# A change to a kernel

A Trainium2 kernel in raw Bass. Each change is traced through the code before it is run; then its result is given, and at the end why.

## The inputs

The reference program's inputs, by name, type and shape:

~~~text
x: float32 [8, 512, 256]
itok_B_0_8: int32 [8]
condB_tauraws: float32 [8]
cond_256: float32 [8, 64]
condB_bn2: float32 [8]
cond_1024: float32 [8, 256]
L0_cond_W1: float32 [10, 256, 64]
L0_cond_b1: float32 [10, 64]
L0_cond_W2: float32 [10, 64, 256]
L0_cond_b2: float32 [10, 256]
L0_cond_gamma: float32 [10, 256]
L0_cond_beta: float32 [10, 256]
L0_ffn_Wg: float32 [8, 256]
L0_ffn_W1: float32 [8, 256, 1024]
L0_ffn_b1: float32 [8, 1024]
L0_ffn_W2: float32 [8, 1024, 256]
L0_ffn_b2: float32 [8, 256]
L1_cond_tau_ctx: float32 []
L1_cond_Wg: float32 [256, 512]
L1_cond_bg: float32 [256]
L1_cond_Wn1: float32 [64, 256]
L1_cond_bn1: float32 [64]
L1_cond_Wsoma: float32 [256, 256]
L1_cond_bsoma: float32 [256]
L1_cond_Wtemp: float32 [256, 256]
L1_cond_btemp: float32 [256]
L1_cond_Wout: float32 [256, 256]
L1_cond_gamma: float32 [256]
L1_cond_beta: float32 [256]
L1_ffn_router_w: float32 [64, 256]
L1_ffn_w_gate: float32 [64, 256, 192]
L1_ffn_w_up: float32 [64, 256, 192]
L1_ffn_w_down: float32 [64, 192, 256]
L1_ffn_ws_gate_up: float32 [256, 384]
L1_ffn_ws_down: float32 [192, 256]
~~~

## The kernel

This version passes the check below. Parts that the changes do not touch are left out, as marked.

~~~python
from contextlib import ExitStack
import concourse.bass as bass
from concourse import mybir
F32 = mybir.dt.float32
F32R = mybir.dt.float32r
BF16 = mybir.dt.bfloat16
I32 = mybir.dt.int32
U32 = mybir.dt.uint32
ALU = mybir.AluOpType
ACT = mybir.ActivationFunctionType
AX = mybir.AxisListType
P = 128
B, S, H = 8, 512, 256
TOK = B * S
CT = H // P
# ... lines 16 to 19 left out
D = 8
HD = D // 2
DRIVES, TRACES = 3, 3
HN = H // 4
# ... lines 24 to 30 stand in the diff
def level(m, per=1):
    return (m + 1 + CREDIT) * per
def wait_moved(eng, sem, m, per):
    if not isinstance(m, int) or m >= 0:
        eng.wait_ge(sem, (m + 1) * per)
def settle(eng, tally):
    eng.sem_inc(tally, 1)
def build(nc, t):
    ctx = ExitStack()
    credited = []
    def sb(name, shape, dt=F32):
        return ctx.enter_context(nc.sbuf_tensor(name, shape, dt))
    def sem(name, per=1):
        s = ctx.enter_context(nc.semaphore(name))
        if per:
            credited.append((s, per))
        return s
    out = t["out"]
    x_rows = t["x"].rearrange("b s h -> (b s) h")
    n0_rows = nc.dram_tensor("n0_rows", (TOK, H), F32, kind="Internal").ap()
    x1_rows = nc.dram_tensor("x1_rows", (TOK, H), F32, kind="Internal").ap()
    m_rows = nc.dram_tensor("m_rows", (2, D * S), F32, kind="Internal").ap()
    odd_rows = nc.dram_tensor("odd_rows", (TOK + P, H), F32, kind="Internal").ap()
    z_rows = nc.dram_tensor("z_rows", (TOK + P, ZW), F32, kind="Internal").ap()
    with ctx:
        ident = sb("ident", [P, P])
# ... lines 57 to 60 left out
        tri = sb("tri", [P, P], BF16)
        before = sb("before", [NT, NT], BF16)
# ... lines 63 to 69 stand in the diff
        b1_0 = sb("b1_0", [P, E0, FT0])
        wg1 = sb("wg1", [P, 2 * CT, H])
# ... lines 72 to 74 left out
        wn1 = sb("wn1", [P, CT, HN])
        wn2 = sb("wn2", [HN, D])
        router = sb("router", [P, CT, E1])
# ... lines 78 to 83 left out
        bn1 = sb("bn1", [HN, 1])
        bn2_h = sb("bn2_h", [D, 1])
        gam1 = sb("gam1", [P, CT])
        bet1 = sb("bet1", [P, CT])
        tau = sb("tau", [P, D + 1])
        alpha = sb("alpha", [P, D + 1])
        blend = sb("blend", [P, CT, D])
# ... lines 91 to 97 left out
        def sb(name, shape, dt=F32):
            return ctx_of[0].enter_context(nc.sbuf_tensor(name, shape, dt))
# ... lines 100 to 143 left out
        ctx_of[0] = outer
        SLOT = CT * S
# ... lines 146 to 165 stand in the diff
        rstd1 = sb("rstd_b", [P, TT])
        shift1 = sb("shift_b", [P, TT])
        zrow = sb("zrow", [P, TT, ZW])
        zT = sb("zT", [P, CT, S])
        top8 = sb("top8", [P, TT, 8])
        rep = sb("rep", [P, TT, E1])
        neg = sb("neg", [P, TT, E1])
        mask = sb("mask", [P, TT, E1])
        ex = sb("ex", [P, TT, E1])
# ... lines 175 to 189 left out
        cmp = sb("cmp", [P, 4, P])
        pos = sb("pos", [P, 4])
# ... lines 192 to 202 stand in the diff
        hrow = [sb(f"hrow{p}", [P, FF1]) for p in range(2)]
        hidT = [sb(f"hidT{p}", [P, 2, P]) for p in range(2)]
        ys = [sb(f"ys{i}", [P, H]) for i in range(4)]
        share = [sb(f"share{i}", [P, 1]) for i in range(4)]
        bank = ctx.enter_context(nc.psum_tensor("bank", [P, 8, 512], F32))
# ... lines 208 to 211 left out
        decay = bank[:, 7, 0:D + 1]
        def h1_bank(n):
# ... lines 214 to 219 stand in the diff
        LAST = slice(P - FR, P)
        assert FR == P - FR
        loaded0 = sem("loaded0", 0)
        loaded1 = sem("loaded1", 0)
        x1_set = sem("x1_set", 0)
        z_dummy = sem("z_dummy", 0)
        zeros_set = sem("zeros_set", 0)
        ident_set = sem("ident_set", 0)
        consts = sem("consts", 0)
        tally = sem("tally", 0)
        prep1 = sem("prep1", 0)
        prep1a = sem("prep1a", 0)
        N_CONST0 = 2
        a_x = [sem(f"a_x{p}", 16) for p in range(2)]
        a_in = [sem(f"a_in{p}", 16 * 6) for p in range(2)]
        a_stored = [sem(f"a_stored{p}", 16) for p in range(2)]
        a_xTm, a_xT, a_hm, a_h, a_ad, a_y, a_mv, a_rstd, a_nrm, a_nT, a_yT, a_lgm, a_lg = (
            sem("a_" + n) for n in ("xTm", "xT", "hm", "h", "ad", "y", "mv", "rstd", "nrm", "nT", "yT", "lgm", "lg"))
        credits = [len(credited)]
        k_sub, k_exp, k_prob, k_pT, k_sel, k_idx, k_lists, k_rev, k_tab = (
            sem("k_" + n, 0) for n in ("sub", "exp", "prob", "pT", "sel", "idx", "lists", "rev", "tab"))
        b_w1, b_w2 = sem("b_w1", 16), sem("b_w2", 32)
        b_w1h, b_w1l, b_w2h, b_w2l = sem("b_w1h"), sem("b_w1l"), sem("b_w2h"), sem("b_w2l")
        b_hi, b_lo, b_xraw = sem("b_hi"), sem("b_lo"), sem("b_xraw")
        b_got = [sem(f"b_got{p}", 0) for p in range(2)]
        b_put = [sem(f"b_put{p}", 0) for p in range(2)]
        b_take, b_place = sem("b_take"), sem("b_place")
        b_T, b_exT, b_hm, b_h, b_o, b_oa, b_out = (
            sem("b_" + n) for n in ("T", "exT", "hm", "h", "o", "oa", "out"))
        credits.append(len(credited))
        c_m8, c_t8, c_mod, c_gb, c_scan, c_add = (sem("c_" + n) for n in ("m8", "t8", "mod", "gb", "scan", "add"))
        c_no = sem("c_no", TT)
        c_mst = sem("c_mst", 16)
        c_mdl = [sem(f"c_mdl{n}", 16) for n in range(2)]
        c_pad, e_pad = sem("c_pad", 0), sem("e_pad", 0)
        c_in = [sem(f"c_in{p}", 16) for p in range(2)]
        c_xr, c_zst, c_ost = sem("c_xr", 16), sem("c_zst", 16), sem("c_ost", 16)
        (c_Tm, c_x1T, c_ctx, c_wgm, c_wgt, c_gat, c_h1m, c_h1, c_som, c_so, c_u,
         c_tem, c_gt, c_pr, c_om, c_mv, c_rs, c_zm, c_zT, c_lgm, c_neg, c_ex, c_top, c_zr,
         c_bm, c_bt, c_hsB, c_am, c_at, c_hsA, c_dm, c_fin) = (
            sem("c_" + n) for n in (
                "Tm", "x1T", "ctx", "wgm", "wgt", "gat", "h1m", "h1", "som", "so", "u",
# ... lines 262 to 269 stand in the diff
            sem("e_" + n) for n in ("ms", "R", "Rc", "B", "S", "G", "slot", "T", "xT", "gu", "sg", "h", "hT", "hc", "d", "ys"))
        block = ctx.enter_context(nc.Block())
# ... lines 272 to 283 left out
        def added(b, d):
            return level((D - 1) * b + d - 1)
# ... lines 286 to 290 left out
        def _(sp):
            def a_load(b):
                h, p = divmod(b, 2)
                sp.wait_ge(a_y, level(b - 2))
                lang = sp.value_load(t["ids"][0:1, b:b + 1], min_val=0, max_val=LANGS - 1)
                sp.dma_start(xt[p][:, :, :], x_rows[b * S:(b + 1) * S, :].rearrange("(t p) c -> p t c", p=P)).then_inc(a_x[p], 16)
                sp.dma_start(w1c[p][:, :, :], t["aW1"].rearrange("l (c p) a -> l p c a", p=P)[bass.ds(lang, 1), :, :, :].rearrange("l p c a -> (l p) c a")).then_inc(a_in[p], 16)
                sp.dma_start(w2c[p][0:AD, :], t["aW2"][bass.ds(lang, 1), :, :].rearrange("l a c -> (l a) c")).then_inc(a_in[p], 16)
                sp.dma_start(w2c[p][AD:AD + 1, :], t["ab2"][bass.ds(lang, 1), :]).then_inc(a_in[p], 16)
                sp.dma_start(b1c[p][:, :], t["ab1"][bass.ds(lang, 1), :].rearrange("l a -> a l")).then_inc(a_in[p], 16)
                sp.dma_start(gam0[:, b, :], t["agam"][bass.ds(lang, 1), :, :].rearrange("l p c -> (l p) c")).then_inc(a_in[p], 16)
                sp.dma_start(bet0[:, b, :], t["abet"][bass.ds(lang, 1), :, :].rearrange("l p c -> (l p) c")).then_inc(a_in[p], 16)
            for b in range(B):
                a_load(b)
            def b_load(g, last):
                for q in range(2):
                    e = 2 * g + q
                    sp.wait_ge(b_w1l, level(e - 1))
                    sp.dma_start(w1s[:, :].rearrange("p (c f) -> p c f", c=CT), t["fW1"].rearrange("e (c p) f -> e p c f", p=P)[bass.ds(e, 1), :, :, :].rearrange("e p c f -> (e p) c f")).then_inc(b_w1, 16)
                    sp.wait_ge(b_w2l, level(e - 1))
                    sp.wait_ge(b_oa, level(2 * (e - 2) + 1))
                    sp.dma_start(w2s[:, :].rearrange("p (f c) -> p f c", c=H), t["fW2"].rearrange("e (f p) c -> e p f c", p=P)[bass.ds(e, 1), :, :, :].rearrange("e p f c -> (e p) f c")).then_inc(b_w2, 16)
                    sp.dma_start(b2r[q][:, :], t["fb2"][bass.ds(e, 1), :].to_broadcast([P, H])).then_inc(b_w2, 16)
            ffn(sp, b_load)
            wait_moved(sp, b_put[0], E0 - 1, 64)
            def c_load(n):
                sp.wait_ge(c_Tm, level(n - 2))
# ... lines 318 to 326 stand in the diff
                if b == 0 and n == 1:
                    sp.wait_ge(b_oa, level(2 * E0 - 1))
                sp.dma_start(md[n].rearrange("p d s -> p (d s)"), m_rows[b % 2:b % 2 + 1, n * HD * S:(n + 1) * HD * S].to_broadcast([P, HD * S])).then_inc(c_mdl[n], 16)
# ... lines 330 to 334 left out
            def row_in(q):
                sp.wait_ge(c_fin, level(q - 1))
                sp.dma_start(xr[:, :, :], x1_rows[q * S:(q + 1) * S, :].rearrange("(t p) c -> p t c", p=P)).then_inc(c_xr, 16)
            def z_store(q):
                sp.wait_ge(c_no, level(q, TT))
                sp.wait_ge(c_zr, level(q))
                sp.dma_start(z_rows[q * S:(q + 1) * S, :].rearrange("(t p) c -> p t c", p=P), zrow[:, :, :]).then_inc(c_zst, 16)
            def row_store(q):
                sp.wait_ge(c_fin, level(q))
                sp.dma_start(out[q * S:(q + 1) * S, :].rearrange("(t p) c -> p t c", p=P), ost[:, :, :]).then_inc(c_ost, 16)
            def c_step(b):
                if b > -1 and on(b + 2):
# ... lines 347 to 363 stand in the diff
                if on(b - 2) and b != B:
                    z_store(b - 2)
                if ahead(b + 1):
# ... lines 367 to 372 stand in the diff
            sp.wait_ge(e_sum, 16)
        @block.gpsimd
        def _(pool):
            G = nc.gpsimd
            G.memset(ident[:, :], 0.0)
            pool.drain()
            G.memset(hT[AD:AD + 1, :], 1.0)
            pool.drain()
            G.affine_select(out=ident[:, :], in_=ident[:, :], compare_op=ALU.not_equal, fill=1.0, base=0,
                            pattern=[[-1, P]], channel_multiplier=1)
            pool.drain().then_inc(ident_set, 1)
            G.memset(ws_db[0:P - FR, :], 0.0)
            pool.drain()
            G.memset(tri[:, :], 1.0)
            pool.drain()
            G.memset(before[:, :], 1.0)
            pool.drain()
            G.memset(mhalf[:, :], -0.5)
            pool.drain()
            G.iota(iota_f[:, :], [[1, P]], base=0, channel_multiplier=0, allow_small_or_imprecise_dtypes=True)
# ... lines 393 to 416 left out
            def a_pow(b):
# ... lines 418 to 422 left out
                G.tensor_tensor(rstd[p][:, :], veps[:, :], mhalf[:, :], ALU.pow).then_inc(a_rstd, 1)
# ... lines 424 to 426 left out
            for first in (True, False):
# ... lines 428 to 430 left out
                G.tensor_tensor(lo[0][:, :], src[:, :], hi[0][:, :].bitcast(F32), ALU.subtract).then_inc(split, 1)
# ... lines 432 to 435 left out
            def b_gather(g, r):
# ... lines 437 to 439 left out
                G.tensor_copy(take[p][:, :], idxT[:, 4 * p:4 * p + 4, bass.ds(e, 1)].rearrange("p b e -> p (b e)")).then_inc(b_take, 1)
# ... lines 441 to 445 left out
            def b_put_index(g, r):
# ... lines 447 to 450 left out
                G.tensor_copy(put[p][:, :], idxT[:, 4 * p:4 * p + 4, bass.ds(e, 1)].rearrange("p b e -> p (b e)")).then_inc(b_place, 1)
# ... lines 452 to 461 left out
            def rstd_of(q):
# ... lines 463 to 469 left out
                G.tensor_tensor(shift1[:, :], shift1[:, :], rstd1[:, :], ALU.mult).then_inc(c_rs, 1)
            def drive_of(b, d):
                n = D * b + d
                if d % HD == 0:
                    pool.wait_ge(c_mdl[d // HD], level(b, 16))
                pool.wait_ge(c_gb, level(n))
                pool.wait_ge(c_scan, level(n - DRIVES))
                G.tensor_tensor(drive[n % DRIVES], gb[d % 2],
                                md[d // HD][:, d % HD, :].unsqueeze(1).to_broadcast([P, CT, S]), ALU.mult).then_inc(c_u, 1)
            def add_trace(b, d):
                pool.wait_ge(c_scan, level(D * b + d))
# ... lines 481 to 483 left out
                G.tensor_tensor(acc[b % 2][:, :, :], acc[b % 2][:, :, :], trace[((D - 1) * b + d - 1) % TRACES], ALU.add).then_inc(c_add, 1)
# ... lines 485 to 495 left out
            def step(b):
# ... lines 497 to 523 left out
                    drive_of(b, 5)
                if on(b):
# ... lines 526 to 532 stand in the diff
                drive_of(0, 0)
                b_put_index(E0 // 2 - 1, 3)
# ... lines 535 to 540 left out
                G.memset(hsB[0:P - FR, :], 0.0).then_inc(c_pad, 1)
            conditioning(front_only, step)
# ... lines 543 to 551 stand in the diff
                pool.wait_ge(e_ys, level(e))
# ... lines 553 to 566 stand in the diff
                           odd_rows[0:TOK, :].rearrange("(a r) c -> a (r c)", a=P),
                           accum_op=ALU.add, max_dma_last_dim=8192).then_inc(e_sum, 16)
        @block.scalar
        def _(act):
            A = nc.scalar
# ... lines 572 to 574 left out
            def a_xT_out(b):
                act.wait_ge(a_xTm, level(b))
                act.wait_ge(a_hm, level(b - 1))
                A.activation(xT[:, :, :], two(0), ACT.Copy).then_inc(a_xT, 1)
            def a_front(b):
                act.wait_ge(a_hm, level(b))
                act.wait_ge(a_ad, level(b - 1))
                A.activation(hT[0:AD, :], bank[0:AD, 2, :], ACT.Relu, bias=b1c[b % 2][:, :]).then_inc(a_h, 1)
            def a_back(b):
                act.wait_ge(a_nT, level(b))
                act.wait_ge(a_lgm, level(b - 1))
                for c in range(CT):
                    o = A.activation(yT[:, c, :], bank[:, 5 + c, :], ACT.Identity,
                                     bias=bet0[:, b, c:c + 1], scale=gam0[:, b, c:c + 1])
# ... lines 589 to 603 left out
            act.dma_start(x1_rows.rearrange("(a r) c -> a (r c)", a=P), x_rows.rearrange("(a r) c -> a (r c)", a=P)).then_inc(x1_set, 16)
            act.wait_ge(zeros_set, 1)
# ... lines 606 to 612 stand in the diff
            for first in (True, False):
                src, dst, came, split = ((w1s, w1_hi, b_w1, b_w1h) if first else (w2s, w2_hi, b_w2, b_w2h))
                act.wait_ge(came, level(0, 16 if first else 32))
                for n in range(4):
                    A.activation(dst[0][:, n * 512:(n + 1) * 512], src[:, n * 512:(n + 1) * 512], ACT.Copy).then_inc(split, 1)
            n = 0
            for dst, src in (
# ... lines 620 to 624 left out
                    (wn2[:, :], t["cWn2T"]),
# ... lines 626 to 630 left out
                    (ws_db[LAST, :], t["wsd"][P:FF1, :]),
# ... lines 632 to 644 left out
            WC = CT * FF0 // 4
# ... lines 646 to 653 left out
            def b_group(g, last):
                for r in range(4):
                    s, e, p, q = 4 * g + r, 2 * g + (r >> 1), r & 1, r >> 1
                    act.wait_ge(b_o, level(s - 1))
                    for f in range(FT0 + 1):
                        if f < FT0:
# ... lines 660 to 662 left out
                            A.activation(h1_raw[f % 4][:, :], bank[:, 2 + f % 4, :], ACT.Gelu_apprx_tanh,
                                         bias=b1_0[:, bass.ds(e, 1), f]).then_inc(b_h, 1)
                        if f:
                            act.wait_ge(b_h, level(8 * s + f - 1))
                            A.activation(h1_hi[:, f - 1, :], h1_raw[(f - 1) % 4][:, :], ACT.Copy).then_inc(b_hi, 1)
# ... lines 668 to 673 left out
            A.activation(blend[:, :, :], blend[:, :, :], ACT.Exp)
            act.drain().then_inc(prep1, 1)
            def weighted(b, d):
# ... lines 677 to 679 left out
                act.wait_ge(c_u, level(D * b + d - 2))
                for c in range(CT):
                    o = A.activation(gb[d % 2][:, c, :], gated2[b % 2][:, c, :], ACT.Copy, scale=blend[:, c, d:d + 1])
                o.then_inc(c_gb, 1)
            def x1T_out(n):
# ... lines 685 to 687 left out
                A.activation(x1T[:, :, :], two(4), ACT.Copy).then_inc(c_x1T, 1)
            def wg_out(n):
                act.wait_ge(c_wgm, level(n))
                for c in range(CT):
                    o = A.activation(bank[:, 2 + c, :], bank[:, 2 + c, :], ACT.Tanh, bias=bg_h[:, c:c + 1], scale=0.5)
                o.then_inc(c_wgt, 1)
# ... lines 694 to 709 stand in the diff
                for c in range(CT):
                    o = A.activation(soma[n % 2][:, c, :], bank[:, 2 + c, :], ACT.Gelu, bias=bsoma[:, c:c + 1])
                o.then_inc(c_so, 1)
            def gate_out(q):
                act.wait_ge(c_tem, level(q))
                for c in range(CT):
                    o = A.activation(bank[:, 4 + c, :], bank[:, 4 + c, :], ACT.Tanh, bias=btemp_h[:, c:c + 1], scale=0.5)
                o.then_inc(c_gt, 1)
            def normalise(q):
# ... lines 719 to 721 left out
                for j in range(TT):
                    A.activation(zrow[:, j, 0:H], rows4(0)[:, j, :], ACT.Identity, bias=shift1[:, j:j + 1],
                                 scale=rstd1[:, j:j + 1]).then_inc(c_no, 1)
            def z_out(q):
                act.wait_ge(c_zm, level(q))
                act.wait_ge(c_am, level(q - 1))
                for c in range(CT):
                    o = A.activation(zT[:, c, :], bank[:, z_bank(q) + c, :], ACT.Identity, bias=bet1[:, c:c + 1],
                                     scale=gam1[:, c:c + 1])
                o.then_inc(c_zT, 1)
            def shared_b_out(q):
                act.wait_ge(c_bm, level(q))
                act.wait_ge(c_hsB, level(q - 1))
                A.activation(sgB[:, :], bank[0:FR, 2, :], ACT.Tanh, scale=0.5).then_inc(c_bt, 1)
            def exponentials(q):
                act.wait_ge(c_neg, level(q))
                act.wait_ge(c_zr, level(q - 1))
                A.activation(ex[:, :, :], neg[:, :, :], ACT.Exp).then_inc(c_ex, 1)
            def shared_out(q):
                act.wait_ge(c_am, level(q))
                A.activation(sgA[:, :], bank[:, 2, :], ACT.Tanh, scale=0.5).then_inc(c_at, 1)
# ... lines 743 to 806 left out
            def silu(e):
                act.wait_ge(e_gu, level(e))
                act.wait_ge(e_h, level(e - 2))
                A.activation(sg1[e % 2][:, :], bank[:, 4 + e % 2, 0:FF1], ACT.Silu).then_inc(e_sg, 1)
            def hidden_out(e):
                act.wait_ge(e_hT, level(e))
                act.wait_ge(e_d, level(e - 2))
                A.activation(hidT[e % 2][:, :, :].rearrange("p k c -> p (k c)"), bank[:, 6 + e % 2, 0:2 * P],
                             ACT.Copy).then_inc(e_hc, 1)
            def rows_out(e):
                act.wait_ge(e_d, level(e))
                wait_moved(act, e_put[e % 2], e // 2 - 2, 16)
                A.activation(ys[e % 4][:, :], bank[:, 6 + e % 2, H:2 * H], ACT.Copy).then_inc(e_ys, 1)
            for e in range(E1 + 2):
                if e < E1:
                    silu(e)
                if 0 < e <= E1:
                    hidden_out(e - 1)
                if e >= 2:
                    rows_out(e - 2)
        @block.vector
# ... lines 828 to 834 stand in the diff
                V.tensor_tensor(y[p][:, :, :], rows4(3), xt[p][:, :, :], ALU.add).then_inc(a_y, 1)
                dve.drain()
# ... lines 837 to 914 left out
            WC = CT * FF0 // 4
            def w_lo(e, q, first, n):
# ... lines 917 to 919 left out
                at = slice(n * WC, (n + 1) * WC)
# ... lines 921 to 982 left out
            def scan_unit(b, d):
                dve.wait_ge(c_u, level(D * b + d))
# ... lines 985 to 987 left out
                else:
                    n = (D - 1) * b + d - 1
                    dve.wait_ge(c_add, level(n - TRACES))
# ... lines 991 to 995 left out
            def add_trace(b, d):
                dve.wait_ge(c_scan, level(D * b + d))
# ... lines 998 to 1000 left out
                V.tensor_tensor(acc[b % 2][:, :, :], acc[b % 2][:, :, :], trace[((D - 1) * b + d - 1) % TRACES], ALU.add).then_inc(c_add, 1)
# ... lines 1002 to 1008 left out
            def gate_in(n):
                dve.wait_ge(c_wgt, level(n))
                dve.wait_ge(c_gb, level(D * (n - 2) + D - 1))
                V.scalar_tensor_tensor(gated2[n % 2], two(2), 1.0, x1T, ALU.add,
                                       ALU.mult).then_inc(c_gat, 1)
            def gate_soma(q):
                dve.wait_ge(c_gt, level(q))
                dve.wait_ge(c_so, level(q))
                dve.wait_ge(c_om, level(q - 1))
                V.scalar_tensor_tensor(prodT[:, :, :], two(4), 1.0, soma[q % 2][:, :, :], ALU.add,
                                       ALU.mult).then_inc(c_pr, 1)
            def stats(q):
                dve.wait_ge(c_om, level(q))
# ... lines 1022 to 1029 left out
            def to_exponents():
                V.tensor_tensor(neg[:, :, :], lgp, top8[:, :, 0:1].to_broadcast([P, TT, E1]), ALU.subtract).then_inc(c_neg, 1)
# ... lines 1032 to 1050 left out
            def shared_b(q):
# ... lines 1052 to 1055 left out
                V.tensor_tensor(hsB[LAST, :], hsB[LAST, :], bank[LAST, 2, :], ALU.mult).then_inc(c_hsB, 1)
# ... lines 1057 to 1077 left out
            def prep(k, part):
                if part == 0:
                    dve.wait_ge(e_R, level(k - 1))
                    V.tensor_copy(mstat[:, :, :], mask_all[:, bass.ds(4 * k, 4), :]).then_inc(e_ms, 1)
                elif part == 1:
                    dve.wait_ge(e_R, level(k))
                    dve.wait_ge(e_G, level(k - 1))
                    V.tensor_copy(Rx[:, :, 0:P], bank[0:NT, prep_bank(k), :].rearrange("p (i s) -> p i s", i=4)).then_inc(e_Rc, 1)
                elif part == 2:
                    dve.wait_ge(e_B, level(k))
                    V.tensor_copy(Bf[:, :], bank[0:NT, prep_bank(k) + 1, 508:512])
                    dve.drain()
                    V.tensor_tensor(Bn[:, :], Bf[:, :], Rx[:, :, P - 1], ALU.add)
                    V.tensor_copy(Rx[:, :, P], Bf[:, :])
                    dve.drain()
                    slot_no = iota_f[0:NT, :].unsqueeze(1).to_broadcast([NT, 4, P])
                    V.tensor_tensor(ge[:, :, :], slot_no, Bf[:, :].unsqueeze(2).to_broadcast([NT, 4, P]), ALU.is_ge)
                    V.tensor_tensor(lt[:, :, :], slot_no, Bn[:, :].unsqueeze(2).to_broadcast([NT, 4, P]), ALU.is_lt)
                    dve.drain()
                    V.tensor_tensor(sel[:, :, :], ge[:, :, :], lt[:, :, :], ALU.mult).then_inc(e_S, 1)
                else:
                    grp = rows4(prep_bank(k))
                    dve.wait_ge(e_G, level(k))
                    V.tensor_copy(meta[:, :, :], grp[:, :, P:P + 3])
                    dve.drain()
                    V.tensor_scalar(cb[:, :], meta[:, :, 0], -1.0, iota_p[:, :], ALU.mult, ALU.add)
                    dve.drain()
                    V.tensor_tensor(cmp[:, :, 0:P - 1], grp[:, :, 0:P - 1], cb[:, :].unsqueeze(2).to_broadcast([P, 4, P - 1]), ALU.is_le)
                    dve.drain()
                    V.tensor_reduce(pos[:, :], cmp[:, :, 0:P - 1], AX.X, ALU.add)
                    dve.drain()
                    V.scalar_tensor_tensor(slot_f[:, :], pos[:, :], dummy_row[:, :], meta[:, :, 1], ALU.subtract, ALU.add)
                    dve.drain()
                    V.tensor_tensor(slot_g[:, :], slot_f[:, :], meta[:, :, 2], ALU.mult)
                    dve.drain()
                    V.tensor_scalar(slots[:, bass.ds(4 * k, 4)], slot_g[:, :], dummy_row[:, :], None, ALU.add).then_inc(e_slot, 1)
# ... lines 1114 to 1187 left out
            dve.drain()
            def xgT_out(e):
# ... lines 1190 to 1198 stand in the diff
                dve.wait_ge(e_sg, level(e))
                dve.wait_ge(e_hT, level(e - 2))
                V.scalar_tensor_tensor(hrow[e % 2][:, :], bank[:, 4 + e % 2, FF1:2 * FF1], share[e % 4][:, :],
                                       sg1[e % 2][:, :], ALU.mult, ALU.mult).then_inc(e_h, 1)
            xgT_out(0)
# ... lines 1204 to 1212 stand in the diff
                    dve.drain()
# ... lines 1214 to 1223 stand in the diff
            grant(pe, credits[1], credits[2])
            pe.wait_ge(ident_set, 1)
            pe.wait_ge(loaded0, 16 * N_CONST0)
            def a_xT_in(b):
# ... lines 1228 to 1230 left out
                for c in range(CT):
                    for j in range(TT):
                        o = T.transpose(bank[:, c, j * P:(j + 1) * P], xt[p][:, j, c * P:(c + 1) * P], ident[:, :])
                o.then_inc(a_xTm, 1)
            def a_hidden(b):
# ... lines 1236 to 1239 left out
                for c in range(CT):
                    o = T.matmul(bank[0:AD, 2, :], w1c[p][:, c, :], xT[:, c, :], start=(c == 0), stop=(c == CT - 1))
# ... lines 1242 to 1285 left out
            T.transpose(bank[:, 1, P:2 * P], gidx_f[:, :], ident[:, :]).then_inc(k_idx, 1)
            pe.wait_ge(k_lists, 1)
            T.matmul(bank[:, 2, 0:B * E0], flip[:, :], lists[:, 0, 1, :], start=True, stop=True)
            T.matmul(bank[:, 2, B * E0:2 * B * E0], flip[:, :], lists[:, 1, 1, :], start=True, stop=True).then_inc(k_rev, 1)
# ... lines 1290 to 1297 left out
            def b_group(g, last):
                for r in range(4):
# ... lines 1300 to 1303 left out
                    for f in range(FT0):
                        pe.wait_ge(b_h, level(8 * s + f - 4))
                        for c in range(CT):
                            at = slice(c * FF0 + f * P, c * FF0 + (f + 1) * P)
# ... lines 1308 to 1316 left out
                    for j in range(4):
                        rows = slice(j * P, (j + 1) * P)
# ... lines 1319 to 1335 left out
            def x1T_in(n):
                pe.wait_ge(c_in[n % 2], level(n // 2, 16))
                pe.wait_ge(c_fin, level(n - 4))
                if n == 1:
                    pe.wait_ge(c_t8, level(0))
                pe.wait_ge(c_pr, level(n - 3))
                for c in range(CT):
                    for j in range(TT):
                        o = T.transpose(bank[:, 4 + c, j * P:(j + 1) * P], x1t[n % 2][:, j, c * P:(c + 1) * P], ident[:, :])
                o.then_inc(c_Tm, 1)
            def h1_in(n):
                pe.wait_ge(c_x1T, level(n))
                pe.wait_ge(c_t8, level(n - 1))
                for c in range(CT):
                    o = T.matmul(bank[0:HN, h1_bank(n), :], wn1[:, c, :], x1T[:, c, :], start=(c == 0), stop=(c == CT - 1))
                o.then_inc(c_h1m, 1)
            def temp_in(q):
                pe.wait_ge(c_add, added(q, D - 1))
                if q + 2 < B:
                    pe.wait_ge(c_x1T, level(q + 2))
                pe.wait_ge(c_fin, level(q - 2))
# ... lines 1357 to 1363 stand in the diff
                project(2, wg1, [x1T[:, 0, :], x1T[:, 1, :], ctxT[:, 0, :], ctxT[:, 1, :]]).then_inc(c_wgm, 1)
# ... lines 1365 to 1367 left out
            def out_in(q):
                pe.wait_ge(c_pr, level(q))
                pe.wait_ge(c_top, level(q - 1))
                for j in range(TT):
                    for c in range(CT):
                        o = T.matmul(rows4(0)[:, j, :], prodT[:, c, j * P:(j + 1) * P], wout[:, c, :],
                                     start=(c == 0), stop=(c == CT - 1))
                o.then_inc(c_om, 1)
            def z_in(q):
                for j in range(TT):
                    pe.wait_ge(c_no, level(q - 1, TT) + (j + 1 if z_bank(q) else TT))
                    for c in range(CT):
                        o = T.transpose(bank[:, z_bank(q) + c, j * P:(j + 1) * P], zrow[:, j, c * P:(c + 1) * P], ident[:, :])
# ... lines 1381 to 1418 left out
            def prep(k, part):
                if part == 0:
                    pe.wait_ge(e_ms, level(k))
                    pe.wait_ge(e_slot, level(k - 1))
                    for i in range(4):
                        o = T.matmul(bank[0:NT, prep_bank(k), i * P:(i + 1) * P], mstat[:, i, :], tri[:, :], start=True, stop=True)
                    o.then_inc(e_R, 1)
                elif part == 1:
                    pe.wait_ge(e_Rc, level(k))
                    settle(pe, tally)
                    T.matmul(bank[0:NT, prep_bank(k) + 1, 508:512], before[:, :], Rx[:, :, P - 1], start=True, stop=True).then_inc(e_B, 1)
                else:
                    pe.wait_ge(e_S, level(k))
                    for i in range(4):
                        o = T.matmul(rows4(prep_bank(k))[:, i, 0:P + 3], sel[:, i, :], Rx[:, i, :], start=True, stop=True)
                    o.then_inc(e_G, 1)
# ... lines 1435 to 1484 left out
            def row_0(j):
                if j == 0:
                    x1T_in(0)
                elif j == 1:
                    h1_in(0)
                    pe.wait_ge(prep1a, 2)
                elif j == 2:
# ... lines 1492 to 1498 left out
                pe.wait_ge(b_oa, level(2 * E0 - 1))
# ... lines 1500 to 1513 stand in the diff
                    o = T.matmul(bank[:, 4 + e % 2, 0:2 * FF1], xgT[e % 4][:, c, :],
                                 wex[e % RING][:, c * 2 * FF1:(c + 1) * 2 * FF1], start=(c == 0), stop=(c == CT - 1))
                o.then_inc(e_gu, 1)
            def hidden_in(e):
                pe.wait_ge(e_h, level(e))
                pe.wait_ge(e_ys, level(e - 2))
                T.transpose(bank[:, 6 + e % 2, 0:P], hrow[e % 2][:, 0:P], ident[:, :])
                T.transpose(bank[:, 6 + e % 2, P:2 * P], hrow[e % 2][:, FR:FF1], ident[:, :]).then_inc(e_hT, 1)
            def down(e):
# ... lines 1523 to 1525 left out
                w, o = wring[e % RING], bank[:, 6 + e % 2, H:2 * H]
                for n in range(2):
                    at = CT * 2 * FF1 + n * H
                    m = T.matmul(o, hidT[e % 2][:, n, :], w[:, at:at + H], start=(n == 0), stop=(n == 1))
                m.then_inc(e_d, 1)
# ... lines 1531 to 1537 stand in the diff
                    hidden_in(e - 1)
                if e + 2 < E1:
                    rows_in(e + 2)
                if e >= 2:
# ... lines 1542 to 1551 stand in the diff
    ("cWn2T", "cond_256", "transposed"), ("cbn2", "condB_bn2", ""), ("blendT", "cond_1024", "transposed"),
    ("aW1", "L0_cond_W1", ""), ("ab1", "L0_cond_b1", ""), ("aW2", "L0_cond_W2", ""),
# ... lines 1554 to 1560 left out
    ("mwp", "L1_ffn_w_*", "packed"), ("mwd", "L1_ffn_w_down", "packed"),
    ("wsgu", "L1_ffn_ws_gate_up", ""), ("wsd", "L1_ffn_ws_down", ""),
]
def kernel(**inputs):
# ... lines 1565 to 1569 left out
    gate, up = (np.asarray(inputs[name]).reshape(E1, CT, P, FF1).swapaxes(1, 2) for name in ("L1_ffn_w_gate", "L1_ffn_w_up"))
# ... lines 1571 to 1590 left out
~~~

## The check

Each version is built for the chip and then run in the instruction-level simulator with its race detector on. The run must end, and the outputs must be finite and agree with the reference within bounds. A version can fail by a data race, a semaphore race, a deadlock, NaN or inf, wrong values, a read of memory that it has not written, or a refusal by the build. The simulator fills memory that was never written with NaN and refuses most reads of bytes that still belong to an earlier tile.

## Change 1, to the kernel above

~~~diff
--- before.py
+++ after.py
@@ -24,7 +24,9 @@
 E1, TOPK, CAP, FF1 = 64, 8, 128, 192
 NT = TOK // P
 ZW = H + E1
-RING = 11
+RING = 24
+OWN = 5
+ROWS = 6
 WW = CT * 2 * FF1 + 2 * H
 EPS = 1e-5
 CREDIT = 12
@@ -63,7 +65,8 @@
         mhalf = sb("mhalf", [P, TT])
         rowbase = sb("rowbase", [P, 1], I32)
         rowbase_f = sb("rowbase_f", [P, 1])
-        zeros = sb("zeros", [P, TOK // 4 * H // P])
+        own = sb("own", [P, OWN * WW])
+        zeros = own[:, 0:TOK // 4 * H // P]
         wg0 = sb("wg0", [P, CT, E0])
         gam0 = sb("gam0", [P, B, CT])
         bet0 = sb("bet0", [P, B, CT])
@@ -146,20 +149,19 @@
         head = sb("head", [P, 4 * SLOT])
         x1t = [head[:, p * SLOT:(p + 1) * SLOT].rearrange("p (t h) -> p t h", t=TT) for p in range(2)]
         x1T, ctxT = (head[:, n * SLOT:(n + 1) * SLOT].rearrange("p (c s) -> p c s", c=CT) for n in (2, 3))
-        gated_0 = sb("gated_0", [P, CT, S])
-        h1T = sb("h1T", [HN, S])
-        t8 = sb("t8", [D, S])
-        m8 = sb("m8", [D, S])
-        soma = [sb(f"soma{p}", [P, CT, S]) for p in range(2)]
-        md_0 = sb("md_0", [P, HD, S])
-        gb_0 = sb("gb_0", [P, CT, S])
-        body = sb("body", [P, (4 + DRIVES + TRACES) * SLOT])
-        md = [md_0[:, :, :], body[:, 0:2 * SLOT].rearrange("p (d s) -> p d s", d=HD)]
-        parts = [body[:, n * SLOT:(n + 1) * SLOT].rearrange("p (c s) -> p c s", c=CT) for n in range(2, 4 + DRIVES + TRACES)]
-        gated2, gb = [gated_0[:, :, :], parts[0]], [gb_0[:, :, :], parts[1]]
+        wide = sb("wide", [P, 41 * SLOT // 2])
+        body, mid, tail = wide[:, 0:10 * SLOT], wide[:, 10 * SLOT:31 * SLOT // 2], wide[:, 31 * SLOT // 2:41 * SLOT // 2]
+        def pair(area, n):
+            return area[:, n * SLOT:(n + 1) * SLOT].rearrange("p (c s) -> p c s", c=CT)
+        def drives4(area):
+            return area[:, 0:2 * SLOT].rearrange("p (d s) -> p d s", d=HD)
+        md = [drives4(mid), drives4(body)]
+        parts = [pair(body, n) for n in range(2, 4 + DRIVES + TRACES)]
+        gated2, gb = [pair(mid, 2), parts[0]], [pair(mid, 3), parts[1]]
         drive, trace = parts[2:2 + DRIVES], parts[2 + DRIVES:]
-        acc = [sb(f"acc{p}", [P, CT, S]) for p in range(2)]
-        prodT = sb("prodT", [P, CT, S])
+        h1T, t8, m8 = (mid[0:rows, 4 * SLOT + n * S:4 * SLOT + (n + 1) * S] for n, rows in enumerate((HN, D, D)))
+        soma, acc = ([pair(tail, 2 * n + p) for p in range(2)] for n in range(2))
+        prodT = pair(tail, 4)
         stat1 = sb("stat1", [P, TT, 6])
         mv1 = sb("mv_b", [P, TT, 2])
         veps1 = sb("veps1", [P, TT])
@@ -192,11 +194,12 @@
         slot_f = sb("slot_f", [P, 4])
         slot_g = sb("slot_g", [P, 4])
         slots = sb("slots", [P, E1], I32)
-        xg1 = [sb(f"xg1_{i}", [P, ZW]) for i in range(4)]
+        xg1 = [sb(f"xg1_{i}", [P, ZW]) for i in range(ROWS)]
         xgT = [sb(f"xgT{i}", [P, CT, P]) for i in range(4)]
         HEADS = 4 * SLOT // WW
-        wring = [(head[:, i * WW:(i + 1) * WW] if i < HEADS else body[:, (i - HEADS) * WW:(i - HEADS + 1) * WW])
-                 for i in range(RING)]
+        FREED = OWN + HEADS + 31 * SLOT // 2 // WW
+        wring = [area[:, i * WW:(i + 1) * WW] for area, n in ((own, OWN), (head, HEADS), (wide, RING - OWN - HEADS))
+                 for i in range(n)]
         wex = [w[:, 0:CT * 2 * FF1 + H] for w in wring]
         wdb = [w[:, CT * 2 * FF1 + H:WW] for w in wring]
         sg1 = [sb(f"sg1_{p}", [P, FF1]) for p in range(2)]
@@ -214,6 +217,8 @@
             return 6 if n else 4
         def prep_bank(k):
             return 6 if k == 0 else 1
+        def prep_start(k):
+            return 4 * k - 8 - (0 if k < 4 else 1 if k == 4 else 2)
         def z_bank(q):
             return 6 if q == B - 1 else 0
         FR = FF1 - P
@@ -262,8 +267,8 @@
                 "tem", "gt", "pr", "om", "mv", "rs", "zm", "zT", "lgm", "neg", "ex", "top", "zr",
                 "bm", "bt", "hsB", "am", "at", "hsA", "dm", "fin"))
         credits.append(len(credited))
-        e_w = [sem(f"e_w{i}", 0) for i in range(RING)]
-        e_got = [sem(f"e_got{i}", 0) for i in range(4)]
+        e_w = [sem(f"e_w{i}", 0) for i in range(RING // 2)]
+        e_got = [sem(f"e_got{i}", 0) for i in range(ROWS)]
         e_put = [sem(f"e_put{p}", 0) for p in range(2)]
         e_sum = sem("e_sum", 0)
         (e_ms, e_R, e_Rc, e_B, e_S, e_G, e_slot, e_T, e_xT, e_gu, e_sg, e_h, e_hT, e_hc, e_d, e_ys) = (
@@ -318,9 +323,10 @@
                 sp.dma_start(x1t[n % 2], x1_rows[n * S:(n + 1) * S, :].rearrange("(t p) c -> p t c", p=P)).then_inc(c_in[n % 2], 16)
             def e_load(e):
                 r = e % RING
-                sp.wait_ge(e_d, level(e - RING))
-                sp.dma_start(wex[r], t["mwp"][e, :, :]).then_inc(e_w[r], 16)
-                sp.dma_start(wdb[r][LAST, :], t["mwd"][e, :, :]).then_inc(e_w[r], 16)
+                if e >= RING:
+                    sp.wait_ge(e_d, level(e - RING))
+                sp.dma_start(wex[r], t["mwp"][e, :, :]).then_inc(e_w[r // 2], 16)
+                sp.dma_start(wdb[r][LAST, :], t["mwd"][e, :, :]).then_inc(e_w[r // 2], 16)
             def m_load(b, n):
                 sp.wait_ge(c_mst, level(b, 16))
                 sp.wait_ge(c_u, level(D * (b - 1) + n * HD + HD - 1))
@@ -347,17 +353,21 @@
                     c_load(b + 2)
                 if b == 1:
                     wait_moved(sp, b_put[1], E0 - 1, 64)
+                if b == 3:
+                    sp.wait_ge(z_dummy, 16 * 6)
+                    for e in range(OWN):
+                        e_load(e)
                 if b == B - 1:
                     sp.wait_ge(c_som, level(B - 1))
                     sp.wait_ge(c_gat, level(B - 1))
-                    for e in range(HEADS):
+                    for e in range(OWN, OWN + HEADS):
                         e_load(e)
                 if on(b - 2):
                     row_in(b - 2)
                 if b == B:
                     z_store(B - 2)
                     sp.wait_ge(c_add, added(B - 1, D - 1))
-                    for e in range(HEADS, RING):
+                    for e in range(OWN + HEADS, FREED):
                         e_load(e)
                 if ahead(b + 1):
                     m_load(b + 1, 0)
@@ -367,6 +377,10 @@
                     m_load(b + 1, 1)
                 if on(b - 2):
                     row_store(b - 2)
+                if b == B:
+                    sp.wait_ge(c_om, level(B - 1))
+                    for e in range(FREED, RING):
+                        e_load(e)
             conditioning(c_first, c_step)
             for e in range(RING, E1):
                 e_load(e)
@@ -526,7 +540,10 @@
                     drive_of(b, 6)
                 if b == B:
                     pool.wait_ge(c_add, added(B - 1, D - 1))
-                    for r in range(RING):
+                    for r in range(FREED):
+                        G.memset(wdb[r][0:P - FR, :], 0.0)
+                    pool.wait_ge(c_om, level(B - 1))
+                    for r in range(FREED, RING):
                         o = G.memset(wdb[r][0:P - FR, :], 0.0)
                     o.then_inc(e_pad, 1)
             def front_only():
@@ -543,9 +560,9 @@
             pool.wait_ge(z_dummy, 16 * 6)
             pool.wait_ge(c_zst, level(B - 1, 16))
             def e_gather(e):
-                i = e % 4
+                i = e % ROWS
                 pool.wait_ge(e_slot, level(e // 4))
-                pool.wait_ge(e_xT, level(e - 4))
+                pool.wait_ge(e_xT, level(e - ROWS))
                 G.indirect_dma_start(xg1[i][:, :], None, z_rows[:, :],
                                      bass.IndirectOffsetOnAxis(ap=slots[:, e:e + 1], axis=0)).then_inc(e_got[i], 16)
             def e_scatter(e):
@@ -553,14 +570,17 @@
                 wait_moved(pool, e_put[e % 2], e // 2 - 1, 16)
                 G.indirect_dma_start((out, odd_rows)[e % 2][:, :], bass.IndirectOffsetOnAxis(ap=slots[:, e:e + 1], axis=0),
                                      ys[e % 4][:, :], None, compute_op=ALU.add).then_inc(e_put[e % 2], 16)
-            for e in range(4):
+            for e in range(ROWS):
                 e_gather(e)
             pool.wait_ge(c_ost, level(B - 1, 16))
+            ahead_to = ROWS
             for e in range(E1 + 3):
-                if e + 4 < E1:
-                    e_gather(e + 4)
                 if e >= 3:
                     e_scatter(e - 3)
+                goal = min(E1, e + 1 + ROWS) if e > 3 else 8
+                for n in range(ahead_to, goal):
+                    e_gather(n)
+                ahead_to = goal
             for p in range(2):
                 wait_moved(pool, e_put[p], E1 // 2 - 1, 16)
             pool.dma_start(out[0:TOK, :].rearrange("(a r) c -> a (r c)", a=P),
@@ -606,7 +626,7 @@
             act.dma_start(z_rows[TOK:TOK + P, :], zeros[:, 0:ZW]).then_inc(z_dummy, 16)
             for n in range(4):
                 rows = odd_rows[n * TOK // 4:(n + 1) * TOK // 4, :]
-                act.dma_start(rows.rearrange("(a r) c -> a (r c)", a=P), zeros[:, :]).then_inc(z_dummy, 16)
+                act.dma_start(rows.rearrange("(a r) c -> a (r c)", a=P), zeros).then_inc(z_dummy, 16)
             act.dma_start(odd_rows[TOK:TOK + P, :], zeros[:, 0:H]).then_inc(z_dummy, 16)
             act.wait_ge(k_sub, 1)
             A.activation(lg0[:, :, :, :], lg0[:, :, :, :], ACT.Exp).then_inc(k_exp, 1)
@@ -694,16 +714,16 @@
             def h1_out(n):
                 act.wait_ge(c_h1m, level(n))
                 act.wait_ge(c_m8, level(n - 1))
-                A.activation(h1T[:, :], bank[0:HN, h1_bank(n), :], ACT.Gelu, bias=bn1[:, :]).then_inc(c_h1, 1)
+                A.activation(h1T, bank[0:HN, h1_bank(n), :], ACT.Gelu, bias=bn1[:, :]).then_inc(c_h1, 1)
             def t8_out(n):
                 act.wait_ge(c_m8, level(n))
-                A.activation(t8[:, :], bank[0:D, h1_bank(n), :], ACT.Tanh, bias=bn2_h[:, :], scale=0.5).then_inc(c_t8, 1)
+                A.activation(t8, bank[0:D, h1_bank(n), :], ACT.Tanh, bias=bn2_h[:, :], scale=0.5).then_inc(c_t8, 1)
                 act.drain()
                 act.wait_ge(c_mst, level(n - 1, 16))
-                A.activation(m8[:, :], t8[:, :], ACT.Copy, bias=2.0).then_inc(c_mod, 1)
+                A.activation(m8, t8, ACT.Copy, bias=2.0).then_inc(c_mod, 1)
                 act.wait_ge(c_mdl[1], level(n - 2, 16))
                 act.wait_ge(c_mod, level(n))
-                act.dma_start(m_rows[n % 2:n % 2 + 1, :].rearrange("o (d s) -> (o d) s", d=D), m8[:, :]).then_inc(c_mst, 16)
+                act.dma_start(m_rows[n % 2:n % 2 + 1, :].rearrange("o (d s) -> (o d) s", d=D), m8).then_inc(c_mst, 16)
             def soma_out(n):
                 act.wait_ge(c_som, level(n))
                 act.wait_ge(c_pr, level(n - 2))
@@ -828,7 +848,7 @@
         def _(dve):
             V = nc.vector
             grant(dve, 0, credits[0])
-            V.memset(zeros[:, :], 0.0).then_inc(zeros_set, 1)
+            V.memset(zeros, 0.0).then_inc(zeros_set, 1)
             def a_front(b):
                 p = b % 2
                 dve.wait_ge(a_ad, level(b))
@@ -1190,9 +1210,9 @@
                 i = e % 4
                 dve.wait_ge(e_T, level(e))
                 dve.wait_ge(e_gu, level(e - 4))
-                V.tensor_copy(share[i][:, :], xg1[i][:, H + e:H + e + 1])
+                V.tensor_copy(share[i][:, :], xg1[e % ROWS][:, H + e:H + e + 1])
                 for c in range(CT):
-                    o = V.tensor_scalar(xgT[i][:, c, :], bank[:, 3 * (i % 2), c * P:(c + 1) * P],
+                    o = V.tensor_scalar(xgT[i][:, c, :], bank[:, 3 * (e % 2), c * P:(c + 1) * P],
                                         gam1[:, c:c + 1], bet1[:, c:c + 1], ALU.mult, ALU.add)
                 o.then_inc(e_xT, 1)
             def hidden(e):
@@ -1204,9 +1224,9 @@
             xgT_out(1)
             prep(1, 2)
             for e in range(E1):
-                k, i = e // 4, e % 4
-                if k + 2 < E1 // 4 and i == 0 and k:
-                    prep(k + 2, 0)
+                for k in range(3, E1 // 4):
+                    if e == prep_start(k):
+                        prep(k, 0)
                 hidden(e)
                 if e == 0:
                     prep(1, 3)
@@ -1214,10 +1234,11 @@
                     prep(2, 0)
                 if e + 2 < E1:
                     xgT_out(e + 2)
-                if k == 0 and i > 0:
-                    prep(2, i)
-                elif 0 < k and k + 2 < E1 // 4 and i < 3:
-                    prep(k + 2, i + 1)
+                if 0 < e < 4:
+                    prep(2, e)
+                for k in range(3, E1 // 4):
+                    if 0 <= e - prep_start(k) < 3:
+                        prep(k, e - prep_start(k) + 1)
         @block.tensor
         def _(pe):
             T = nc.tensor
@@ -1357,7 +1378,7 @@
                 project(4, wtemp, [acc[q % 2][:, 0, :], acc[q % 2][:, 1, :]]).then_inc(c_tem, 1)
             def t8_in(n):
                 pe.wait_ge(c_h1, level(n))
-                T.matmul(bank[0:D, h1_bank(n), :], wn2[:, :], h1T[:, :], start=True, stop=True).then_inc(c_m8, 1)
+                T.matmul(bank[0:D, h1_bank(n), :], wn2[:, :], h1T, start=True, stop=True).then_inc(c_m8, 1)
             def wg_in(n):
                 pe.wait_ge(c_ctx, level(n))
                 pe.wait_ge(c_hsA, level(n - 3))
@@ -1500,14 +1521,13 @@
             conditioning(front_only, step)
             pe.wait_ge(c_fin, level(B - 1))
             def rows_in(e):
-                i = e % 4
-                wait_moved(pe, e_got[i], e // 4, 16)
+                wait_moved(pe, e_got[e % ROWS], e // ROWS, 16)
                 pe.wait_ge(e_xT, level(e - 2))
                 for c in range(CT):
-                    o = T.transpose(bank[:, 3 * (i % 2), c * P:(c + 1) * P], xg1[i][:, c * P:(c + 1) * P], ident[:, :])
+                    o = T.transpose(bank[:, 3 * (e % 2), c * P:(c + 1) * P], xg1[e % ROWS][:, c * P:(c + 1) * P], ident[:, :])
                 o.then_inc(e_T, 1)
             def gate_up(e):
-                wait_moved(pe, e_w[e % RING], e // RING, 32)
+                wait_moved(pe, e_w[e % RING // 2], e // RING, 64)
                 pe.wait_ge(e_xT, level(e))
                 pe.wait_ge(e_h, level(e - 2))
                 for c in range(CT):
@@ -1531,7 +1551,6 @@
             rows_in(0)
             rows_in(1)
             for e in range(E1 + 2):
-                k, i = e // 4, e % 4
                 if e < E1:
                     gate_up(e)
                 if 0 < e <= E1:
@@ -1542,10 +1561,11 @@
                     down(e - 2)
                 if e == 0:
                     prep(1, 2)
-                if k == 0 and i > 0:
-                    prep(2, i - 1)
-                elif 0 < k and k + 2 < E1 // 4 and i < 3:
-                    prep(k + 2, i)
+                if 0 < e < 4:
+                    prep(2, e - 1)
+                for k in range(3, E1 // 4):
+                    if 0 <= e - prep_start(k) < 3:
+                        prep(k, e - prep_start(k))
 N_LOADED1 = 22
 LAYOUT = [
     ("x", "x", ""), ("ids", "itok_B_0_8", ""), ("tau", "condB_tauraws", ""),
~~~

### Trace

1. Hunks in order.
- Constants: `RING` 11 to 24, `OWN = 5`, `ROWS = 6`.
- `zeros` becomes a view of the new `own`.
- Separate tiles and `body` merge into `wide`, cut into `body`, `mid`, `tail`.
- `xg1` goes to 6 tiles; `wring` spans `own`, `head`, `wide`; `FREED` is new.
- `prep_start` is new. `e_w` has 12 semaphores (one per slot pair), `e_got` 6.
- SP: `e_load` is guarded, with loads at steps 3, 7 and 8 (two groups).
- Pool: pad memsets are split by a `c_om` wait; the gather window is 6 and scatter goes first.
- ACT, DVE, PE: view spellings, `e % ROWS` indices, the `e_w` wait of 64, new prep timing.

2. Geometry. `SLOT` = 2*512 = 1024, `WW` = 768+512 = 1280. `wide` is 20992 floats: body 0:10240, mid 10240:15872, tail 15872:20992. In mid, `md[0]` takes 0:2048, `gated2[0]` 2048:3072, `gb[0]` 3072:4096, and h1T, t8, m8 follow at 4096, 4608, 5120, ending at 5632, exactly its size. `parts` has 8 entries: one gated2, one gb, three drives, three traces. In tail, soma is pairs 0,1, acc 2,3 and prodT 4, ending at 5120. Nothing overlaps.

3. Ring areas. `HEADS` = 4096//1280 = 3. `FREED` = 5+3+15872//1280 = 5+3+12 = 20. Slots 8..19 cover wide 0:15360, stopping exactly where m8 begins. Slots 20..23 cover 15360:20480: m8, soma, acc and part of prodT. 16 slots need 20480 floats, within 20992.

4. Space. The old group sums in bytes to 4096+6144+8192+8192+4096+40960+8192+4096 = 83968, and `wide` is 20992*4 = 83968. `own` is 25600 against 8192 for the old `zeros`, so +17408. `xg1` adds 2*1280 = 2560. Growth is 19968 B per partition. Too many declarations are left out to form a total; this stays a residual risk, also in the earlier phases, since `own` lives through all of them.

5. Are zeros still being read when slot 0 is loaded? `zeros` is own 0:2048, slots 0 and 1. The readers are one z_rows DMA, four odd_rows DMAs and one tail DMA, 6 in all, each 16 on `z_dummy`. SP at step 3 has `sp.wait_ge(z_dummy, 16 * 6)` before any `e_load`. The full count means every read has landed. ACT issues these after `zeros_set` and well before conditioning. Closed for SP. Pool's memset of `wdb[0]`, columns 1024:1280, is also inside zeros. SP in step 3, behind that wait, issues `m_load(4, n)`, and pool's `drive_of(4, ..)` waits `c_mdl`, so the z_dummy wait precedes the memset transitively.

6. Do the load and the memset of one slot collide? `wex` is columns 0:1024. `wdb` is 1024:1280, with the DMA on partitions 64:128 and the memset on 0:64. They are disjoint.

7. Is mid dead when slots up to 19 are written? The gate is `c_add` at `added(B-1, D-1)` = level(55). The last add follows the last scan, which follows the last `c_u`. Each `c_u` product has read gb and md, each gb write has read gated2. t8 is read by the m8 copy, then `c_mod`, the `m_rows` DMA, `c_mst`, `m_load`, `c_mdl`, and the pool. h1T is read by the matmul giving `c_m8`, which ACT waits for before t8. All of this precedes the gate, on SP and on pool.

8. Is tail dead after `c_om` level(7)? `out_in(7)` reads prodT and increments `c_om` on its last matmul. It waited `c_pr`, whose op reads soma[1] after `c_gt`, and `c_gt` follows `temp_in(7)`, the reader of acc. m8 went out under `c_mst`, which SP itself waited on in `m_load(7, ..)`. Safe on the printed lines.

9. Can the new `c_om` waits deadlock? `c_om(7)` needs `c_pr(7)`, `c_top(6)`, and through `temp_in(7)` the final add and `c_fin(5)`. SP at step 8 has already issued `row_in(6)`, `z_store(6)` and `row_store(6)`. What remains is `row_in(7)` and q=7 work, and for q=7 `stats` begins with a wait on `c_om(7)` itself. Pool's wait is the last item of `step(8)`, since `def front_only` follows. `rstd_of` lies in hidden lines 497 to 523, or wherever the step calls it, but always before this block. `z_store(6)` belongs to step 8, so q=6's rstd belongs there at the latest. Only q=7 work is left for step 9. No printed cycle.

10. `e_load` guard. With CREDIT 12, `level(0 - 24)` would be negative, and the guard removes it. At e=24, `level(0)` = 13 waits for down(0).

11. `e_w` pairing. Each pair receives 4 DMAs, 64. `e % RING // 2` parses as `(e % 24) // 2`. e=0,1 wait 64 on e_w[0]; e=24,25 wait 128; e=63 uses index 7 and waits 192, fed by (14,15), (38,39), (62,63). Could load 24 supply counts meant for load 1? It waits `e_d(0)`, and PE passed gate_up(0) at 64 before down(0), so both first loads had landed. gate_up(1) also precedes down(0), which runs at iteration 2. Pair (4,5) is loaded at steps 3 and 7, and only 64 passes. The Trainium skill on DMA warns about two transfers sharing one semaphore when a wait stands for just one of them; here every wait stands for the whole pair. Does gate_up(24) wait on load 25, which needs down(1)? That runs at iteration 3. No hang.

12. Gather ring. Gather e waits `e_xT(e-6)`, after both the transposes and the DVE share copy of that tile. PE waits `(e//6+1)*16` on `e_got[e%6]`: e=6 waits 32, e=63 uses index 3 and waits 176, fed by 11 gathers (3, 9, ..., 63). The reader index `xg1[e % ROWS]` matches in both places. Banks 3*(e%2) are unchanged.

13. Pool order. Gathers 4 and 5 wait `e_slot(1)`, from `prep(1, 3)` in DVE iteration 0, which needs only gathers 0..3. Iteration 0 issues 6 and 7, needing `e_xT(1)`. Iteration 4 does scatter(1), then gathers 8, 9, 10 with `e_slot(2)` (DVE iteration 3) and `e_xT(4)`. PE needs gather 8 at iteration 6. Iteration 6: scatter(3), then gather 12 needs `e_slot(3)` from DVE iteration 6. That iteration needs gather 8 at most, already issued, and PE's `hidden_in(5)` needs `e_ys(3)`, which needs no later scatter. Middle, k=8: start 22, done at 24, gather 32 at pool 26. Last, k=15: start 50, done at 52, gather 60 at pool 54. At the end the goal stays 64, and scatters reach 63 at e=66. No cycle.

14. Prep timing. Starts are 4, 7, 10, 14, ..., 50, three iterations each, so no two overlap. DVE runs part j+1 and PE part j at the same iteration, as for prep(2) at e=1..3. At 6 to 7, prep(4,0) follows prep(3,3) directly: it writes mstat after `e_R(3)`; PE part 0 waits `e_slot(3)` before overwriting bank 1; Rx waits `e_G(3)`. Closed.

15. Leftovers. The removed `k, i` in PE and DVE have no printed reader left. `h1T`, `t8`, `m8` are 2-D views starting at partition 0, legal for PE and ACT. Semaphores grow by 3, and the printed ones come to about 146 of the 256 on the core, of which some are reserved.

16. Weighing. No fault is visible. The riskiest new access is loading slots 20..23 over soma, acc and prodT, closed by `sp.wait_ge(c_om, level(B - 1))` with its pool twin. What remains is the SBUF total with 19968 B more, and hidden parts of the pool's step. The forecast is a pass.

Verdict before the run: it passes the check (chance of passing: 82 in 100).

### Result

The version failed with a data race.

~~~text
RaceCondition: Single-core race (core 0)
WRITE(wide) without proper synchronization with prior op READ(w2_lo1) which is PE instruction #2642, but this WRITE is only synchronized with PE instructions through #2640.
Prior Instruction I-10019 :  PE Matmult out=[dt.float32@bank_set+3584:[[4096, 128], [1, 256]]] in=[dt.float32r@w2_lo1_set:[[2048, 128], [1, 256]], dt.float32r@h1_hi_set+256:[[4096, 128], [1, 128]]] start_tensor_calc=False stop_tensor_calc=False tile_size=(128, 128) tile_position=(0, 0) 
Current Instruction I-3488 : ACT Activation wait:S[c_m8]>=12 out=[dt.float32@wide_set+14336:[[20992, 64], [1, 512]]] in=[dt.float32@bank_set+2048:[[4096, 64], [1, 512]], dt.float32@bn1_set:[[1, 64], [1, 1]], 1, 0] func=ActivationFunctionType.Gelu  update:S[c_h1]++1
~~~

## Trying a fix

The current instruction is `h1_out(0)` on ACT: its wait is `c_m8` 12 = `level(-1)`, and it writes `h1T` at wide+14336, 10240 + 4096. Those bytes still belong to `w2_lo1`, which PE matmul #2642 reads; ACT is synchronized with PE only through #2640, which likely precedes the end of the last `b_group`. `h1T` used to lie 1024 floats behind `head`. The new line `body, mid, tail` moves it by 13312 floats, and `md[0]`, `gated2[0]`, `gb[0]` and `soma` move too, while `body` slides forward. A repair must give every early written view its former distance from `head`. A later wait would cover `h1T` alone and delay the overlap. In the old order, 1280-float pieces 0, 1 and 4 to 13 hold only what the `c_add` gate frees, and 2, 3, 14, 15 wait for `c_om`: still 12 and 4 slots.

~~~diff
--- before.py
+++ after.py
@@ -151,5 +151,5 @@
         x1T, ctxT = (head[:, n * SLOT:(n + 1) * SLOT].rearrange("p (c s) -> p c s", c=CT) for n in (2, 3))
         wide = sb("wide", [P, 41 * SLOT // 2])
-        body, mid, tail = wide[:, 0:10 * SLOT], wide[:, 10 * SLOT:31 * SLOT // 2], wide[:, 31 * SLOT // 2:41 * SLOT // 2]
+        mid, body, tail = wide[:, 9 * SLOT // 2:15 * SLOT // 2], wide[:, 15 * SLOT // 2:35 * SLOT // 2], wide[:, 35 * SLOT // 2:41 * SLOT // 2]
         def pair(area, n):
             return area[:, n * SLOT:(n + 1) * SLOT].rearrange("p (c s) -> p c s", c=CT)
@@ -158,9 +158,9 @@
         md = [drives4(mid), drives4(body)]
         parts = [pair(body, n) for n in range(2, 4 + DRIVES + TRACES)]
-        gated2, gb = [pair(mid, 2), parts[0]], [pair(mid, 3), parts[1]]
+        gated2, gb = [pair(wide, 0), parts[0]], [pair(mid, 2), parts[1]]
         drive, trace = parts[2:2 + DRIVES], parts[2 + DRIVES:]
-        h1T, t8, m8 = (mid[0:rows, 4 * SLOT + n * S:4 * SLOT + (n + 1) * S] for n, rows in enumerate((HN, D, D)))
-        soma, acc = ([pair(tail, 2 * n + p) for p in range(2)] for n in range(2))
-        prodT = pair(tail, 4)
+        h1T, t8, m8 = (wide[0:rows, SLOT + n * S:SLOT + (n + 1) * S] for n, rows in enumerate((HN, D, D)))
+        soma, acc = ([pair(area, p) for p in range(2)] for area in (wide[:, 5 * SLOT // 2:9 * SLOT // 2], tail))
+        prodT = pair(tail, 2)
         stat1 = sb("stat1", [P, TT, 6])
         mv1 = sb("mv_b", [P, TT, 2])
@@ -198,6 +198,8 @@
         xgT = [sb(f"xgT{i}", [P, CT, P]) for i in range(4)]
         HEADS = 4 * SLOT // WW
-        FREED = OWN + HEADS + 31 * SLOT // 2 // WW
-        wring = [area[:, i * WW:(i + 1) * WW] for area, n in ((own, OWN), (head, HEADS), (wide, RING - OWN - HEADS))
+        FREED = OWN + HEADS + 12
+        wring = [area[:, i * WW:(i + 1) * WW]
+                 for area, n in ((own, OWN), (head, HEADS), (wide, 2), (wide[:, 4 * WW:14 * WW], 10),
+                                 (wide[:, 2 * WW:4 * WW], 2), (wide[:, 14 * WW:16 * WW], 2))
                  for i in range(n)]
         wex = [w[:, 0:CT * 2 * FF1 + H] for w in wring]
~~~

Every view of `wide` now has its former distance from `head`, so the early writes meet the same earlier tiles under the same waits as in the passing kernel. The space total is unchanged and the ring still has 5 + 3 + 12 + 4 = 24 slots. Piece 4 starts at 5120, past `soma`, and piece 13 ends at 17920, where `acc` begins. Risks are an allocator that places the larger `own` or `xg1` otherwise, and a later fault in the ring or gather waits that the first one hid. Chance of passing: 82 in 100.

The patched version passed the check.

The run confirms that restoring the offsets clears the race, and that ring, gathers and space pass together; the patched version was not run on a chip. The patch cures the fault by placement, adds no wait and keeps all 24 slots, 12 freed early and 4 late. Not quite true is "A later wait would cover `h1T` alone": placed in `h1_out`, it would also hold ACT's later writes. "A repair must" is too strong as well: with PE's work in `row_0` moved so that they cannot deadlock, waits that order every early write after the last use of the bytes under it would also be a correct repair. No hunk was tested alone.

## Why change 1 failed

The deciding rule comes from memory reuse: an engine may write a tile laid over an earlier phase's bytes only after the other engines' last use of them, ordered by a wait, or the tile must be placed elsewhere. `row_0` runs `h1_in(0)`, apparently before the printed `pe.wait_ge(b_oa, level(2 * E0 - 1))`; the calls of `row_0` and the declaration of `w2_lo1` are in lines left out, but the message shows that `h1_out(0)` is not ordered after the read of `w2_lo1`. Before the change `h1_out` had the same waits, and placement kept h1T off bytes that they did not cover.

A chip would be exposed too: the Trainium skill's architecture page says engines synchronize only through semaphores and that unsynced access to the same memory is a real hazard. Weights overwritten before that read could give wrong sums (not run).

The trace in hindsight. No step asked which earlier tiles lie under `wide`. Step 2 ended "Nothing overlaps" after comparing the views only with each other. Steps 7 and 8 asked when the old contents die before ring loads, never who held the bytes before h1T's first write.

Printed code gave the warning. By the old declaration order, `body` spanned columns 7680 to 17920 of today's `wide`, and `m_load` guarded its first view: `if b == 0 and n == 1:` followed by the `b_oa` wait. The change moved `md[0]` to 10240 and h1T to 14336, both inside that range. The `m_load` guard skips `md[0]`, and `h1_out` has no such wait. The patched version puts both back in front of that range.

Step 4 found both totals equal at 83968 bytes and took from that only the space, though the order inside had changed. Step 9 placed `rstd_of` by reasoning about lines it could not see. Step 16 then named the late loads over soma, acc and prodT as the riskiest new access and listed only the SBUF total and hidden pool lines as open, so the moved first writes were never weighed. The deciding counts of steps 11 and 12 hold.

To carry over. When tiles laid over an earlier phase's memory are regrouped, compare each tile's old and new offset, and for each one first written before the phase-end wait check that its new bytes are not still being read. Ordering against later reuse does not cover this.
